# A change to a kernel

A Trainium2 kernel in Tile for eight cores. Each change is traced through the code before it is run; then its result is given, and at the end why.

## The inputs

From the reference program:

~~~python
kernel_name = 'mk_xattn_seq_d1_seqx_r2_9f31bb'
~~~

The reference program's inputs, by name, type and shape, before any split over the cores:

~~~text
x: bfloat16 [16, 512, 512]
ctx_1024: bfloat16 [16, 512, 512]
L0_xattn_wq: bfloat16 [512, 512]
L0_xattn_wk: bfloat16 [512, 512]
L0_xattn_wv: bfloat16 [512, 512]
L0_xattn_bq: bfloat16 [512]
L0_xattn_bk: bfloat16 [512]
L0_xattn_bv: bfloat16 [512]
L0_xattn_wo: bfloat16 [512, 512]
L0_xattn_bo: bfloat16 [512]
L0_xattn_ln1_g: bfloat16 [512]
L0_xattn_ln1_b: bfloat16 [512]
L0_xattn_ln2_g: bfloat16 [512]
L0_xattn_ln2_b: bfloat16 [512]
L0_xattn_w1: bfloat16 [512, 2048]
L0_xattn_b1: bfloat16 [2048]
L0_xattn_w2: bfloat16 [2048, 512]
L0_xattn_b2: bfloat16 [512]
~~~

## The kernel

This version passes the check below.

~~~python
from collections import deque
from contextlib import ExitStack
import ml_dtypes
import numpy as np
import concourse.bass as bass
import concourse.tile as tile
from concourse import mybir
from concourse.libnrt import PhysicalAddress, get_dma_mask_from_physical
from concourse.replica_groups import logical_to_physical_core_id
BF = mybir.dt.bfloat16
F32 = mybir.dt.float32
ACT = mybir.ActivationFunctionType
ALU = mybir.AluOpType
W = "L0_xattn_"
B, S, D, H, HD, FF = 2, 512, 512, 16, 32, 2048
NEG = -1e30
EPS = 1e-5
SCALE = 1.0 / 32.0 ** 0.5
SHIFT = 416.0
SUM_LO, SUM_HI = 1e-33, 1e36
def input_shard_spec():
    s = (("core_a", "core_b", "hbm"), None, None)
    return {"x": s, "ctx_1024": s}
def _tables():
    p = np.arange(128)
    t = np.zeros((128, 5 * 128 + 512), np.float32)
    t[:, 0:128] = np.eye(128)
    for r in range(4):
        for c in (128, 256):
            t[32 * r, c:c + 128] = -1.0
            t[32 * r + 27, c:c + 128] = SHIFT
        t[:, 384 + 32 * r + 27] = 1.0
        for i in range(26):
            d = p - 5 * i
            t[32 * r + 1 + i, 128:256] = np.where(d < 0, 0.0, 2.0 ** (25.0 * np.clip(d, 0, 5)))
            v = np.where((d >= 0) & (d < 5), -(2.0 ** (-25.0 * np.clip(d, 0, 4) - 10)), 0.0)
            t[:, 384 + 32 * r + 1 + i] = v
            t[32 * r + 1 + i, 512:640] = v
    t[:, 640:1152] = np.where(np.arange(512)[None, :] <= p[:, None] + 384, 0.0, NEG)
    return t.astype(ml_dtypes.bfloat16)
def _send_all(tc, every, mine, store):
    n = len(mine)
    with tc.collective(replica_groups=[list(range(8))], shared_outs=[e[:] for e in every], sems=n) as cc:
        for arm in tc.SwitchCoreId([mybir.EngineType.Pool, mybir.EngineType.SP], n=128):
            rank = arm.logical % 8
            base = arm.logical - rank
            dst = logical_to_physical_core_id(base, arm.node_id_4)
            pa = PhysicalAddress.from_phys(dst, node_id=arm.node_id_4)
            if rank == 0:
                cc.wait_entry_barrier(synchronizes=[e[:] for e in every])
                cnt = 0
                for r in range(1, 8):
                    src = logical_to_physical_core_id(base + r, arm.node_id_4)
                    cnt += get_dma_mask_from_physical(src, dst).bit_count()
                for i in range(n):
                    cc.wait_inc(cc.sems[i], cnt, acquire=[every[i][:]])
                    store(i)
            else:
                mask = get_dma_mask_from_physical(int(arm) % 128, dst)
                for i in range(n):
                    cc.remote_dma(every[i][:, rank - 1, :], mine[i][:], remote_sem=cc.sems[i],
                                  pid=pa.pnc, routing_id=pa.rid, dma_engine_mask=mask)
def kernel(tc, ins, outs):
    nc = tc.nc
    out = outs[0]
    x_in, c_in = ins["x"], ins["ctx_1024"]
    w = lambda n: ins[W + n]
    P = 128
    PE, ACTE, DVE = mybir.EngineType.PE, mybir.EngineType.Activation, mybir.EngineType.DVE
    POOL = mybir.EngineType.Pool
    with ExitStack() as st:
        def pool(name, bufs=1, **kw):
            return st.enter_context(tc.tile_pool(name=name, bufs=bufs, **kw))
        const = pool("const")
        work = pool("work", 2)
        ps_att = pool("ps_att", 3, space=bass.MemoryType.PSUM)
        ps_mm = pool("ps_mm", 2, space=bass.MemoryType.PSUM)
        PARTS = [(i, 0, D) for i in range(7)] + [(7, 0, D // 2), (7, D // 2, D // 2)]
        mine = [const.tile([P, n], BF, name=f"mine{j}") for j, (_, _, n) in enumerate(PARTS)]
        x2 = [[const.tile([P, D], F32, name=f"x2_{b}_{t}") for t in range(4)] for b in range(B)]
        wo_t = const.tile([P, 4, D], BF, name="wo")
        w1_t = const.tile([P, 4, FF], BF, name="w1")
        w2_t = const.tile([P, 16, D], BF, name="w2")
        attn_st = st.enter_context(ExitStack())
        ap_ = attn_st.enter_context(tc.tile_pool(name="attn", bufs=1))
        raw_st = attn_st.enter_context(ExitStack())
        raw = raw_st.enter_context(tc.tile_pool(name="raw", bufs=1, side="right"))
        tok = lambda ap, b: ap[b].rearrange("(t p) d -> p t d", p=P)
        kxn = lambda ap: ap.rearrange("(k p) n -> p k n", p=P)
        ctxTs = [raw.tile([P, 4, S], BF, name=f"ctxT{b}") for b in range(B)]
        x_t = [raw.tile([P, 4, D], BF, name=f"xin{b}") for b in range(B)]
        wk_t, wq_t, wv_t = (raw.tile([P, 4, D], BF, name=n) for n in ("wk", "wq", "wv"))
        consts = const.tile([P, 5 * P + 512], BF, name="consts")
        vecs = [const.tile([n, P], BF, name=f"vecs{n}") for n in (16, 24)]
        bob = const.tile([P, D], BF, name="bob")
        b2b = const.tile([P, D], BF, name="b2b")
        tab = nc.inline_tensor(_tables(), name="attn_tables")
        for half, names in enumerate(((("ln1_g", 4), ("ln1_b", 4), ("bq", 4), ("bv", 4)),
                                      (("ln2_g", 4), ("ln2_b", 4), ("b1", 16)))):
            row = 0
            for n, r in names:
                nc.gpsimd.dma_start(out=vecs[half][row:row + r, :], in_=w(n).rearrange("(r p) -> r p", p=P))
                row += r
        half = lambda t, ap, h: nc.scalar.dma_start(out=t[0][:, 2 * h:2 * h + 2, :], in_=tok(ap, 0)[:, 2 * h:2 * h + 2, :])
        cols = lambda t, n, h, q=nc.sync: q.dma_start(out=t[:, :, 256 * h:256 * h + 256],
                                                      in_=kxn(w(n))[:, :, 256 * h:256 * h + 256])
        nc.sync.dma_start_transpose(out=ctxTs[0][:], in_=c_in[0])
        cols(wk_t, "wk", 0, nc.scalar)
        half(x_t, x_in, 0)
        cols(wk_t, "wk", 1, nc.scalar)
        half(x_t, x_in, 1)
        nc.sync.dma_start(out=consts[:, 0:P], in_=tab[:, 0:P])
        nc.sync.dma_start(out=wv_t[:], in_=kxn(w("wv")))
        cols(wq_t, "wq", 0)
        nc.sync.dma_start(out=consts[:, P:], in_=tab[:, P:])
        cols(wq_t, "wq", 1)
        nc.sync.dma_start(out=x_t[1][:], in_=tok(x_in, 1))
        nc.sync.dma_start_transpose(out=ctxTs[1][:], in_=c_in[1])
        nc.sync.dma_start(out=wo_t[:], in_=kxn(w("wo")))
        nc.sync.dma_start(out=bob[:], in_=w("bo")[:].partition_broadcast(P))
        nc.sync.dma_start(out=b2b[:], in_=w("b2")[:].partition_broadcast(P))
        nc.sync.dma_start(out=w1_t[:], in_=kxn(w("w1")))
        nc.sync.dma_start(out=w2_t[:], in_=kxn(w("w2")))
        ident, umask, negsel, vcols, vT = (consts[:, i * P:(i + 1) * P] for i in range(5))
        cmask = consts[:, 5 * P:5 * P + 512]
        mhalf = const.tile([P, 1], F32, name="mhalf")
        nc.gpsimd.memset(mhalf[:], -0.5)
        negc = const.tile([P, 1], F32, name="negc")
        nc.gpsimd.memset(negc[:], -SHIFT * SCALE)
        warm = const.tile([P, 1], F32, name="warm")
        nc.scalar.activation(out=warm[:], in_=negc[:], func=ACT.Exp)
        vt = [ap_.tile([P, 4, H, HD + 1], BF, name=f"v{b}") for b in range(B)]
        for b in range(B):
            nc.gpsimd.memset(vt[b][:, :, :, HD:HD + 1], 1.0)
        mx = [const.tile([P, P], BF, name=f"mx{i}") for i in range(2)]
        fb = attn_st.enter_context(tc.tile_pool(name="exact", bufs=1))
        mxs = fb.tile([P, 4, P], BF, name="mxs")
        vec = [const.tile([P, n], F32, name=f"vec{n}") for n in (16, 24)]
        V_G1, V_B1, V_BQ, V_BV, V_G2, V_B2, V_FF = 0, 4, 8, 12, 16, 20, 24
        vcol = lambda base, i: vec[base // 16][:, base % 16 + i:base % 16 + i + 1]
        recs = [const.tile([P, 8, 8], F32, name=f"recs{b}") for b in range(B)]
        kTs = [ap_.tile([P, 4, S], BF, name=f"kT{b}") for b in range(B)]
        qTs = [ap_.tile([P, 4, S], BF, name=f"qT{b}") for b in range(B)]
        oTs = [const.tile([P, 4, S], BF, name=f"oT{b}") for b in range(B)]
        kT, qT, oT = ([[t[:, g, :] for g in range(4)] for t in ts] for ts in (kTs, qTs, oTs))
        def ln_stats(src):
            s6 = work.tile([P, 6], F32, name="s6", bufs=4)
            mv = work.tile([P, 2], F32, name="mv", bufs=4)
            nc.vector.bn_stats(out=s6[:], in_=src)
            nc.vector.bn_aggr(out=mv[:], in_=s6[:])
            rstd = work.tile([P, 1], F32, name="rstd", bufs=4)
            nc.vector.tensor_scalar(out=rstd[:], in0=mv[:, 1:2], scalar1=EPS, scalar2=None, op0=ALU.add)
            nc.gpsimd.tensor_tensor(out=rstd[:], in0=rstd[:], in1=mhalf[:], op=ALU.pow)
            return mv[:], rstd[:]
        def ln_apply(src, dst, stats, eng):
            mv, rstd = stats
            if eng is nc.vector:
                eng.tensor_scalar(out=dst, in0=src, scalar1=mv[:, 0:1], scalar2=rstd, op0=ALU.subtract, op1=ALU.mult)
                return
            nmr = work.tile([P, 1], F32, name="nmr", bufs=4)
            nc.vector.scalar_tensor_tensor(out=nmr[:], in0=mv[:, 0:1], scalar=-1.0, in1=rstd,
                                           op0=ALU.mult, op1=ALU.mult)
            affine(eng, dst, src, rstd, nmr[:])
        def att_bf():
            return ps_att.tile([P, 2048], BF, name="att")
        def transpose4(srcs, ps=None):
            ps = ps or ps_mm.tile([P, 1024], BF, name="mm")
            for t, s in enumerate(srcs):
                nc.tensor.transpose(ps[:, t * P:(t + 1) * P], s, ident)
            return ps[:, 0:len(srcs) * P]
        def affine(eng, dst, src, scale, bias):
            if eng is nc.scalar:
                nc.scalar.activation(out=dst, in_=src, func=ACT.Identity, scale=scale, bias=bias)
            else:
                eng.tensor_scalar(out=dst, in0=src, scalar1=scale, scalar2=bias, op0=ALU.mult, op1=ALU.add)
        def copy(eng, dst, src):
            if eng is nc.scalar:
                nc.scalar.copy(out=dst, in_=src)
            else:
                eng.tensor_copy(out=dst, in_=src)
        ctxT = [[ctxTs[b][:, c, :] for c in range(4)] for b in range(B)]
        xT = [[raw.tile([P, S], BF, name=f"xT{c}", bufs=2) for c in range(4)] for b in range(B)]
        ctxC = raw.tile([P, 4, S], BF, name="ctxC")
        cmean = raw.tile([P, 4], F32, name="cmean")
        def center_ctx1():
            nc.vector.tensor_reduce(out=cmean[:], in_=ctxTs[1][:, :, 0:P], axis=mybir.AxisListType.X, op=ALU.add)
            nc.gpsimd.tensor_scalar(out=cmean[:], in0=cmean[:], scalar1=-1.0 / P, scalar2=None, op0=ALU.mult)
            for c in range(4):
                nc.gpsimd.tensor_scalar(out=ctxC[:, c, :], in0=ctxTs[1][:, c, :], scalar1=cmean[:, c:c + 1],
                                        scalar2=None, op0=ALU.add)
        xr = raw.tile([P, 4, S], BF, name="xr")
        xn = [[raw.tile([P, D], BF, name=f"xn{t}", bufs=1) for t in range(4)] for b in range(B)]
        mv4, ve4, nm4 = ([work.tile([P, n], F32, name=f"{m}{b}", bufs=1) for b in range(B)]
                         for m, n in (("mv4", 8), ("ve4", 4), ("nm4", 4)))
        def ln_x_stats(b, t):
            s6 = work.tile([P, 6], F32, name="s6", bufs=4)
            nc.vector.bn_stats(out=s6[:], in_=x_t[b][:, t, :])
            nc.vector.bn_aggr(out=mv4[b][:, 2 * t:2 * t + 2], in_=s6[:])
        def ln_x_scale(b):
            mv = mv4[b][:].rearrange("p (t s) -> p t s", s=2)
            nc.vector.tensor_scalar(out=ve4[b][:], in0=mv[:, :, 1], scalar1=EPS, scalar2=None, op0=ALU.add)
            nc.gpsimd.tensor_tensor(out=ve4[b][:], in0=ve4[b][:], in1=mhalf[:].to_broadcast([P, 4]), op=ALU.pow)
            nc.gpsimd.tensor_scalar(out=nm4[b][:], in0=mv[:, :, 0], scalar1=-1.0, scalar2=None, op0=ALU.mult)
            nc.gpsimd.tensor_tensor(out=nm4[b][:], in0=nm4[b][:], in1=ve4[b][:], op=ALU.mult)
        def ln_x_apply(b, t, eng):
            if eng is nc.vector:
                ln_apply(x_t[b][:, t, :], xn[b][t][:], (mv4[b][:, 2 * t:2 * t + 2], ve4[b][:, t:t + 1]), eng)
            else:
                affine(eng, xn[b][t][:], x_t[b][:, t, :], ve4[b][:, t:t + 1], nm4[b][:, t:t + 1])
        def ln_x1():
            ln_x_scale(1)
            for t in range(4):
                ln_x_apply(1, t, nc.gpsimd)
                nc.sync.dma_start_transpose(out=xr[:, :, t * P:(t + 1) * P], in_=xn[1][t][:])
        def finish_x1():
            for c in range(4):
                affine(nc.gpsimd, xT[1][c][:], xr[:, c, :], vcol(V_G1, c), vcol(V_B1, c))
            for b in range(B):
                for t in range(4):
                    nc.gpsimd.tensor_tensor(out=x2[b][t][:], in0=x_t[b][:, t, :], in1=bob[:], op=ALU.add)
        def tr_x(b, c, eng, ps=None):
            ps = transpose4([xn[b][t][:, c * P:(c + 1) * P] for t in range(4)], ps)
            affine(eng, xT[b][c][:], ps, vcol(V_G1, c), vcol(V_B1, c))
        def att_bank():
            return ps_att.tile([P, 2, 512], F32, name="att")[:, 0, :]
        def gemm(lhs, rhs, n=4, ps=None):
            ps = ps or ps_mm.tile([P, 512], F32, name="mm")
            for k in range(n):
                nc.tensor.matmul(ps[:], lhsT=lhs(k), rhs=rhs(k), start=k == 0, stop=k == n - 1)
            return ps
        def proj_k(b, g, eng=nc.vector, ps=None):
            ps = gemm(lambda k: wk_t[:, k, g * P:(g + 1) * P], lambda k: ctxC[:, k, :] if b else ctxT[b][k], ps=ps)
            if b:
                copy(eng, kT[b][g], ps[:])
                return
            jk = work.tile([P, P], BF, name="jk")
            km = work.tile([P, 1], F32, name="km")
            nc.vector.tensor_scalar(out=jk[:], in0=ps[:, 0:P], scalar1=-1.0 / P, scalar2=0.0, op0=ALU.mult, op1=ALU.add,
                                    accum_out=km[:])
            eng.activation(out=kT[b][g], in_=ps[:], func=ACT.Identity, bias=km[:], scale=1.0)
        def proj_q(b, g, eng=nc.vector, ps=None):
            ps = gemm(lambda k: wq_t[:, k, g * P:(g + 1) * P], lambda k: xT[b][k][:], ps=ps)
            if eng is nc.scalar:
                eng.activation(out=qT[b][g], in_=ps[:], func=ACT.Identity, bias=vcol(V_BQ, g), scale=1.0)
            else:
                eng.tensor_scalar(out=qT[b][g], in0=ps[:], scalar1=vcol(V_BQ, g), scalar2=None, op0=ALU.add)
        def proj_v(b, t, eng=nc.vector, ps=None):
            ps = gemm(lambda k: ctxT[b][k][:, t * P:(t + 1) * P], lambda k: wv_t[:, k, :], ps=ps)
            copy(eng, vt[b][:, t, :, 0:HD], ps[:].rearrange("p (h e) -> p h e", h=H))
        rows = [slice(32 * r, 32 * r + 32) for r in range(4)]
        N_OF = [512, 384, 256, 128]
        def att_tiles():
            return [ps_att.tile([P, 2, 512], F32, name="att") for _ in range(2)]
        def scores(ps, off, k, q, kt):
            for r in range(4):
                nc.tensor.matmul(ps[r // 2][:, r % 2, off:off + N_OF[kt]], lhsT=k[rows[r], kt * P:(kt + 1) * P],
                                 rhs=q[rows[r], kt * P:S], start=True, stop=False)
        def first_scores(ps, off, b, g):
            for r in range(4):
                nc.tensor.matmul(ps[r // 2][:, r % 2, off:off + P], lhsT=qT[b][g][rows[r], 0:P],
                                 rhs=kT[b][g][rows[r], 0:P], start=True, stop=False)
            for r in range(4):
                nc.tensor.matmul(ps[r // 2][:, r % 2, off:off + P], lhsT=vT[rows[r], :], rhs=umask[rows[r], :],
                                 start=False, stop=True)
            for pr in range(2):
                nc.vector.tensor_reduce(out=mx[g % 2][:].rearrange("p (r c) -> p r c", r=4)[:, 2 * pr:2 * pr + 2, 0:1],
                                        in_=ps[pr][:, :, off:off + P], axis=mybir.AxisListType.X, op=ALU.max)
        def wall(ps, off, rhs, stop=True):
            for r in range(4):
                nc.tensor.matmul(ps[r // 2][:, r % 2, off:off + P], lhsT=umask[rows[r], :], rhs=rhs[rows[r], :],
                                 start=False, stop=stop)
        def expo(ps, n, name):
            pt = ap_.tile([P, 4, n], BF, name=name, bufs=2)
            exp_into(pt, ps, n)
            return pt
        def exp_into(pt, ps, n):
            for pr in range(2):
                nc.scalar.activation(out=pt[:, 2 * pr:2 * pr + 2, :], in_=ps[pr][:, :, 0:n], func=ACT.Exp,
                                     scale=SCALE, bias=negc[:])
        quads = [(b, g) for b in range(B) for g in range(4)]
        kq = lambda G: (kT[quads[G][0]][quads[G][1]], qT[quads[G][0]][quads[G][1]])
        pts = [[None] * 3 for _ in quads]
        mTs = [None] * 8
        osb = [None] * 8
        def max_T(G, ps=None):
            if ps is None:
                ps = ps_mm.tile([P, 1024], BF, name="mm")
                nc.tensor.transpose(ps[:, S:S + P], mx[G % 2][:], ident)
            mTs[G] = work.tile([P, P], BF, name="mT")
            nc.vector.tensor_copy(out=mTs[G][:], in_=ps[:, S:S + P])
        def sec_first(G):
            ps = att_tiles()
            first_scores(ps, 0, *quads[G])
        def sec_a(G):
            ps = att_tiles()
            scores(ps, 0, *kq(G), 0)
            wall(ps, 0, mTs[G])
            pts[G][0] = expo(ps, 512, "ptA")
        def sec_b(G):
            ps = att_tiles()
            scores(ps, 0, *kq(G), 1)
            wall(ps, 0, vT)
            if G + 1 < 8:
                first_scores(ps, 384, *quads[G + 1])
            pts[G][1] = expo(ps, 384, "ptB")
        def sec_c(G):
            ps = att_tiles()
            scores(ps, 0, *kq(G), 2)
            wall(ps, 0, vT)
            scores(ps, 256, *kq(G), 3)
            wall(ps, 256, vT)
            pts[G][2] = expo(ps, 384, "ptC")
        def pt_block(p, r, qt, kt):
            if kt < 2:
                return p[kt][:, r, (qt - kt) * P:(qt - kt + 1) * P]
            return p[2][:, r, (qt - 2) * P:(qt - 1) * P] if kt == 2 else p[2][:, r, 256:384]
        def pv(v, p, ob, half, rec, ps=None):
            ps = ps or ps_mm.tile([P, 2, 4, HD + 1], F32, name="mm")
            for q2 in range(2):
                qt = 2 * half + q2
                for r in range(4):
                    for kt in range(qt + 1):
                        nc.tensor.matmul(ps[:, q2, r, :], lhsT=pt_block(p, r, qt, kt), rhs=v(kt, r),
                                         start=kt == 0, stop=kt == qt)
            pv_ = ps[:].rearrange("p a b e -> p (a b) e")
            nc.vector.reciprocal(out=rec, in_=pv_[:, :, HD])
            nc.vector.tensor_tensor(out=ob[:, 2 * half:2 * half + 2, :].rearrange("p a (h e) -> p (a h) e", h=4),
                                    in0=pv_[:, :, 0:HD], in1=rec.unsqueeze(2).to_broadcast([P, 8, HD]), op=ALU.mult)
        def do_pv(G, half, ps=None):
            b, g = quads[G]
            if half == 0:
                osb[G] = ap_.tile([P, 4, P], BF, name="osb", bufs=2)
            pv(lambda kt, r: vt[b][:, kt, 4 * g + r, :], pts[G], osb[G], half, recs[b][:, 2 * g + half, :], ps)
        def out_T(dst, bias, ob, ps=None):
            ps = transpose4([ob[:, t, :] for t in range(4)], ps)
            nc.vector.tensor_scalar(out=dst, in0=ps, scalar1=bias, scalar2=None, op0=ALU.add)
        def do_out_T(G, nxt=None):
            b, g = quads[G]
            ps = att_bf() if nxt is None else ps_mm.tile([P, 1024], BF, name="mm")
            for t in range(4):
                nc.tensor.transpose(ps[:, t * P:(t + 1) * P], osb[G][:, t, :], ident)
            if nxt is not None:
                nc.tensor.transpose(ps[:, S:S + P], mx[nxt % 2][:], ident)
                max_T(nxt, ps)
            nc.vector.tensor_scalar(out=oT[b][g], in0=ps[:, 0:S], scalar1=vcol(V_BV, g), scalar2=None, op0=ALU.add)
        def exact_quad(b, g):
            kx = fb.tile([P, S], BF, name="kx")
            qx = fb.tile([P, S], BF, name="qx")
            vx = fb.tile([P, 4, 4, HD + 1], BF, name="vx")
            bx = fb.tile([P, 1], F32, name="bx")
            ox = fb.tile([P, S], BF, name="ox")
            nc.vector.tensor_copy(out=kx[:], in_=kTs[b][:, bass.ds(g, 1), :].rearrange("p a s -> p (a s)"))
            nc.vector.tensor_copy(out=qx[:], in_=qTs[b][:, bass.ds(g, 1), :].rearrange("p a s -> p (a s)"))
            nc.vector.tensor_copy(out=vx[:], in_=vt[b][:, :, bass.ds(4 * g, 4), :])
            nc.vector.tensor_copy(out=bx[:], in_=vec[0][:, bass.ds(V_BV + g, 1)])
            for qt in range(4):
                n = (qt + 1) * P
                ps = att_tiles()
                for r in range(4):
                    nc.tensor.matmul(ps[r // 2][:, r % 2, 0:n], lhsT=qx[rows[r], qt * P:(qt + 1) * P],
                                     rhs=kx[rows[r], 0:n], start=True, stop=True)
                for r in range(4):
                    jl = fb.tile([P, 512], BF, name="jl")
                    nc.vector.tensor_tensor_reduce(
                        out=jl[:, 0:n], in0=ps[r // 2][:, r % 2, 0:n], in1=cmask[:, 384 - qt * P:384 - qt * P + n],
                        scale=1.0, scalar=-3e38, op0=ALU.add, op1=ALU.max, accum_out=mxs[:, qt, 32 * r:32 * r + 1])
            mT = fb.tile([P, S], BF, name="mTs")
            nc.vector.tensor_copy(out=mT[:], in_=transpose4([mxs[:, t, :] for t in range(4)], att_bf()))
            p = []
            for kts in ((0,), (1,), (2, 3)):
                ps = att_tiles()
                off = 0
                for kt in kts:
                    scores(ps, off, kx, qx, kt)
                    wall(ps, off, mT[:, kt * P:(kt + 1) * P], stop=kt == 3)
                    if kt < 3:
                        for r in range(4):
                            nc.tensor.matmul(ps[r // 2][:, r % 2, off + P:off + N_OF[kt]], lhsT=negsel[rows[r], :],
                                             rhs=mT[rows[r], (kt + 1) * P:S], start=False, stop=True)
                    off += N_OF[kt]
                pt = fb.tile([P, 4, off], BF, name=f"px{kts[0]}")
                exp_into(pt, ps, off)
                p.append(pt)
            ob = fb.tile([P, 4, P], BF, name="obx")
            for half in range(2):
                rec = fb.tile([P, 8], F32, name="recx")
                pv(lambda kt, r: vx[:, kt, r, :], p, ob, half, rec[:],
                   ps_att.tile([P, 2, 4, HD + 1], F32, name="att"))
            out_T(ox[:], bx[:], ob, att_bf())
            nc.vector.tensor_copy(out=oTs[b][:, bass.ds(g, 1), :].rearrange("p a s -> p (a s)"), in_=ox[:])
        def flag(b):
            r = recs[b][:].rearrange("p a b -> p (a b)")
            t1 = work.tile([P, 64], F32, name="t1", bufs=1)
            t2 = work.tile([P, 64], F32, name="t2", bufs=1)
            bad = work.tile([P, 1], F32, name="bad", bufs=1)
            nc.vector.tensor_scalar(out=t1[:], in0=r, scalar1=1.0 / SUM_HI, scalar2=None, op0=ALU.is_lt)
            nc.vector.scalar_tensor_tensor(out=t2[:], in0=r, scalar=1.0 / SUM_LO, in1=t1[:], op0=ALU.is_gt, op1=ALU.add,
                                           accum_out=bad[:])
            return bad
        def flag_sum(bad):
            fl = work.tile([1, 1], mybir.dt.int32, name="fl")
            total = work.tile([1, 1], F32, name="total")
            nc.gpsimd.tensor_reduce(out=total[:], in_=bad[:], axis=mybir.AxisListType.C, op=ALU.add)
            nc.gpsimd.tensor_copy(fl[:], total[:])
            return fl
        def fallback(b, fl):
            v = nc.values_load(fl[0:1, 0:1], min_val=0, max_val=128 * 64)
            with tc.If(v != 0, preferred_fallthrough_block=False, name=f"exact{b}"):
                with tc.For_i(0, 4, 1) as g:
                    exact_quad(b, g)
        hT = [[const.tile([P, S], BF, name=f"hT{c}", bufs=1) for c in range(4)] for b in range(B)]
        hn = [None, None]
        stats = {}
        def ln2_apply(b, t):
            ln_apply(x2[b][t][:], hn[b][t][:], stats[b, t], (nc.scalar if t < 3 else nc.vector) if b else nc.gpsimd)
        def out_proj(b, t):
            if t == 0:
                hn[b] = [work.tile([P, D], BF, name="h", bufs=4) for _ in range(4)]
            ps = gemm(lambda g: oTs[b][:, g, t * P:(t + 1) * P], lambda g: wo_t[:, g, :], ps=att_bank() if b else None)
            nc.vector.tensor_tensor(out=x2[b][t][:], in0=ps[:], in1=x2[b][t][:], op=ALU.add)
            stats[b, t] = ln_stats(x2[b][t][:])
            if t:
                ln2_apply(b, t - 1)
        def tr_h(b, c, eng, ps=None):
            ps = transpose4([hn[b][t][:, c * P:(c + 1) * P] for t in range(4)], ps)
            affine(eng, hT[b][c][:], ps, vcol(V_G2, c), vcol(V_B2, c))
        def add_b2(b, c):
            nc.gpsimd.tensor_tensor(out=x2[b][c][:], in0=x2[b][c][:], in1=b2b[:], op=ALU.add)
        gts = [[None] * 16 for _ in range(B)]
        def ffn1(b, f):
            ps = gemm(lambda c: w1_t[:, c, f * P:(f + 1) * P], lambda c: hT[b][c][:], ps=att_bank() if b and f % 2 else None)
            gf = late.tile([P, S], BF, name="gf", bufs=20)
            nc.scalar.activation(out=gf[:], in_=ps[:], func=ACT.Gelu, bias=vcol(V_FF, f), scale=1.0)
            gts[b][f] = gf
        acc = {}
        def ffn2(b, t, part):
            if part == 0:
                acc[b, t] = ps_mm.tile([P, 512], F32, name="mm")
            ps = acc[b, t]
            for f in range(4 * part, 4 * part + 4):
                nc.tensor.matmul(ps[:], lhsT=gts[b][f][:, t * P:(t + 1) * P], rhs=w2_t[:, f, :],
                                 start=f == 0, stop=f == 15)
            if part == 3:
                nc.vector.tensor_tensor(out=mine[b * 4 + t][:], in0=ps[:], in1=x2[b][t][:], op=ALU.add)
        UNITS = {"k": proj_k, "q": proj_q, "v": proj_v, "o": out_proj}
        second = deque((0, t, p) for t in range(4) for p in range(4))
        def run(units):
            for u in units.split():
                if u == "f":
                    ffn2(*second.popleft())
                else:
                    UNITS[u[0]](int(u[1]), int(u[2]))
        with tc.manual_schedule(engines={PE, ACTE, DVE, POOL}):
            def load_vec(h, n):
                vps = ps_mm.tile([P, 1024], BF, name="mm")
                nc.tensor.transpose(vps[:, 0:n], vecs[h][:], ident[0:n, 0:n])
                nc.vector.tensor_copy(out=vec[h][:], in_=vps[:, 0:n])
            dz = work.tile([P, 512], BF, name="dz", bufs=1)
            nc.vector.memset(dz[:], 0.0)
            dps = ps_mm.tile([P, 512], F32, name="mm")
            for _ in range(12):
                nc.tensor.matmul(dps[:], lhsT=dz[:, 0:P], rhs=dz[:], start=True, stop=True)
            for t in range(2):
                ln_x_stats(0, t)
            proj_k(0, 0, nc.scalar)
            ln_x_stats(0, 2)
            proj_k(0, 1, nc.scalar, att_bank())
            ln_x_stats(0, 3)
            ln_x_scale(0)
            proj_k(0, 2, nc.scalar, att_bank())
            for t in range(4):
                ln_x_apply(0, t, nc.vector)
            proj_k(0, 3, nc.scalar)
            load_vec(0, 16)
            proj_v(0, 0, nc.scalar, att_bank())
            tr_x(0, 0, nc.vector, att_bf())
            tr_x(0, 1, nc.vector, att_bf())
            proj_v(0, 1, nc.scalar)
            tr_x(0, 2, nc.vector, att_bf())
            tr_x(0, 3, nc.vector, att_bf())
            for t in mx:
                nc.gpsimd.tensor_copy(t[:], vcols)
            load_vec(1, 24)
            proj_q(0, 0)
            proj_v(0, 2, nc.scalar)
            sec_first(0)
            proj_v(0, 3, nc.scalar)
            max_T(0)
            for q in range(4):
                nc.gpsimd.tensor_copy(mxs[:, q, :], vcols)
            def part_a(G, units):
                sec_a(G)
                run(units)
                if G:
                    do_pv(G - 1, 1)
            def part_b(G, units):
                sec_b(G)
                run(units)
            def part_c(G, units):
                sec_c(G)
                if G:
                    do_out_T(G - 1, G + 1 if G < 7 else None)
                else:
                    max_T(1)
                run(units)
                do_pv(G, 0)
            center_ctx1()
            ln_x_stats(1, 0)
            part_a(0, "q01")
            ln_x_stats(1, 1)
            part_b(0, "q02")
            ln_x_stats(1, 2)
            part_c(0, "k10")
            ln_x_stats(1, 3)
            ln_x1()
            part_a(1, "q03")
            part_b(1, "v10")
            part_c(1, "k11")
            finish_x1()
            part_a(2, "v11")
            part_b(2, "k12")
            part_c(2, "q10")
            part_a(3, "k13")
            part_b(3, "v12")
            part_c(3, "q11")
            part_a(4, "v13")
            fl = flag_sum(flag(0))
            part_b(4, "q12")
            part_c(4, "")
            fallback(0, fl)
            run("o00 o01")
            part_a(5, "o02")
            part_b(5, "o03")
            part_c(5, "q13")
            part_a(6, "")
            ln2_apply(0, 3)
            raw_st.close()
            late = st.enter_context(tc.tile_pool(name="late", bufs=1, side="right", reuse_waits="tile"))
            for c in range(4):
                tr_h(0, c, nc.scalar if c % 2 else nc.vector, att_bf() if c == 1 else None)
            for c in range(4):
                add_b2(0, c)
            for f in range(16):
                ffn1(0, f)
            part_b(6, "f f")
            part_c(6, "f")
            part_a(7, "f")
            part_b(7, "f")
            part_c(7, "f")
            run("f")
            do_pv(7, 1, ps_att.tile([P, 2, 4, HD + 1], F32, name="att"))
            fl = flag_sum(flag(1))
            run("f")
            do_out_T(7)
            run("f f f")
            fallback(1, fl)
            run("o10 f o11 f o12 f o13")
            ln2_apply(1, 3)
            run("f f")
            assert not second
            attn_st.close()
            land = st.enter_context(tc.tile_pool(name="land", bufs=1, reuse_waits="tile"))
            every = [land.tile([P, 7, n], BF, name=f"every{j}") for j, (_, _, n) in enumerate(PARTS)]
            for c in range(4):
                tr_h(1, c, nc.scalar if c % 2 else nc.vector, att_bf())
            for c in range(4):
                add_b2(1, c)
            for f in range(16):
                ffn1(1, f)
            for t in range(3):
                for p in range(4):
                    ffn2(1, t, p)
            for j in (7, 8):
                _, lo, n = PARTS[j]
                ps = ps_mm.tile([P, 512], F32, name="mm")
                for f in range(16):
                    nc.tensor.matmul(ps[:, 0:n], lhsT=gts[1][f][:, 3 * P:4 * P], rhs=w2_t[:, f, lo:lo + n],
                                     start=f == 0, stop=f == 15)
                nc.vector.tensor_tensor(out=mine[j][:], in0=ps[:, 0:n], in1=x2[1][3][:, lo:lo + n], op=ALU.add)
        ov = out.rearrange("(r b) (t p) d -> b t p r d", b=B, p=P)
        def store(j):
            i, lo, n = PARTS[j]
            o = ov[i // 4, i % 4][:, :, lo:lo + n]
            nc.sync.dma_start(out=o[:, 0:1, :], in_=mine[j][:].unsqueeze(1))
            nc.sync.dma_start(out=o[:, 1:8, :], in_=every[j][:])
        _send_all(tc, every, mine, store)
~~~

## The check

Each version is built for the chip and then run in the instruction-level simulator with its race detector on. The run must end, and the outputs must be finite and agree with the reference within bounds. A version can fail by a data race, a semaphore race, a deadlock, NaN or inf, wrong values, a read of memory that it has not written, or a refusal by the build. The simulator fills memory that was never written with NaN and refuses most reads of bytes that still belong to an earlier tile. Tile gives a tile its slot at its first write; tiles of one tag take their slots in the order in which the code first writes them, while other ready work may be reordered; a deadlock over slots is found when the kernel is built.

## Change 1, to the kernel above

~~~diff
--- before.py
+++ after.py
@@ -123,8 +123,6 @@
         nc.sync.dma_start(out=w2_t[:], in_=kxn(w("w2")))
         ident, umask, negsel, vcols, vT = (consts[:, i * P:(i + 1) * P] for i in range(5))
         cmask = consts[:, 5 * P:5 * P + 512]
-        mhalf = const.tile([P, 1], F32, name="mhalf")
-        nc.gpsimd.memset(mhalf[:], -0.5)
         negc = const.tile([P, 1], F32, name="negc")
         nc.gpsimd.memset(negc[:], -SHIFT * SCALE)
         warm = const.tile([P, 1], F32, name="warm")
@@ -149,17 +147,17 @@
             nc.vector.bn_stats(out=s6[:], in_=src)
             nc.vector.bn_aggr(out=mv[:], in_=s6[:])
             rstd = work.tile([P, 1], F32, name="rstd", bufs=4)
-            nc.vector.tensor_scalar(out=rstd[:], in0=mv[:, 1:2], scalar1=EPS, scalar2=None, op0=ALU.add)
-            nc.gpsimd.tensor_tensor(out=rstd[:], in0=rstd[:], in1=mhalf[:], op=ALU.pow)
+            rsqrt(rstd[:], mv[:, 1:2])
             return mv[:], rstd[:]
+        def rsqrt(dst, var):
+            nc.gpsimd.tensor_scalar(out=dst, in0=var, scalar1=EPS, scalar2=-0.5, op0=ALU.add, op1=ALU.pow)
         def ln_apply(src, dst, stats, eng):
             mv, rstd = stats
-            if eng is nc.vector:
+            if eng is not nc.scalar:
                 eng.tensor_scalar(out=dst, in0=src, scalar1=mv[:, 0:1], scalar2=rstd, op0=ALU.subtract, op1=ALU.mult)
                 return
             nmr = work.tile([P, 1], F32, name="nmr", bufs=4)
-            nc.vector.scalar_tensor_tensor(out=nmr[:], in0=mv[:, 0:1], scalar=-1.0, in1=rstd,
-                                           op0=ALU.mult, op1=ALU.mult)
+            nc.gpsimd.tensor_scalar(out=nmr[:], in0=mv[:, 0:1], scalar1=rstd, scalar2=-1.0, op0=ALU.mult, op1=ALU.mult)
             affine(eng, dst, src, rstd, nmr[:])
         def att_bf():
             return ps_att.tile([P, 2048], BF, name="att")
@@ -190,23 +188,17 @@
                                         scalar2=None, op0=ALU.add)
         xr = raw.tile([P, 4, S], BF, name="xr")
         xn = [[raw.tile([P, D], BF, name=f"xn{t}", bufs=1) for t in range(4)] for b in range(B)]
-        mv4, ve4, nm4 = ([work.tile([P, n], F32, name=f"{m}{b}", bufs=1) for b in range(B)]
-                         for m, n in (("mv4", 8), ("ve4", 4), ("nm4", 4)))
+        mv4, ve4 = ([work.tile([P, n], F32, name=f"{m}{b}", bufs=1) for b in range(B)]
+                         for m, n in (("mv4", 8), ("ve4", 4)))
         def ln_x_stats(b, t):
             s6 = work.tile([P, 6], F32, name="s6", bufs=4)
             nc.vector.bn_stats(out=s6[:], in_=x_t[b][:, t, :])
             nc.vector.bn_aggr(out=mv4[b][:, 2 * t:2 * t + 2], in_=s6[:])
         def ln_x_scale(b):
             mv = mv4[b][:].rearrange("p (t s) -> p t s", s=2)
-            nc.vector.tensor_scalar(out=ve4[b][:], in0=mv[:, :, 1], scalar1=EPS, scalar2=None, op0=ALU.add)
-            nc.gpsimd.tensor_tensor(out=ve4[b][:], in0=ve4[b][:], in1=mhalf[:].to_broadcast([P, 4]), op=ALU.pow)
-            nc.gpsimd.tensor_scalar(out=nm4[b][:], in0=mv[:, :, 0], scalar1=-1.0, scalar2=None, op0=ALU.mult)
-            nc.gpsimd.tensor_tensor(out=nm4[b][:], in0=nm4[b][:], in1=ve4[b][:], op=ALU.mult)
+            rsqrt(ve4[b][:], mv[:, :, 1])
         def ln_x_apply(b, t, eng):
-            if eng is nc.vector:
-                ln_apply(x_t[b][:, t, :], xn[b][t][:], (mv4[b][:, 2 * t:2 * t + 2], ve4[b][:, t:t + 1]), eng)
-            else:
-                affine(eng, xn[b][t][:], x_t[b][:, t, :], ve4[b][:, t:t + 1], nm4[b][:, t:t + 1])
+            ln_apply(x_t[b][:, t, :], xn[b][t][:], (mv4[b][:, 2 * t:2 * t + 2], ve4[b][:, t:t + 1]), eng)
         def ln_x1():
             ln_x_scale(1)
             for t in range(4):
@@ -411,16 +403,15 @@
         hT = [[const.tile([P, S], BF, name=f"hT{c}", bufs=1) for c in range(4)] for b in range(B)]
         hn = [None, None]
         stats = {}
-        def ln2_apply(b, t):
-            ln_apply(x2[b][t][:], hn[b][t][:], stats[b, t], (nc.scalar if t < 3 else nc.vector) if b else nc.gpsimd)
+        def ln2_stats(b, t):
+            stats[b, t] = ln_stats(x2[b][t][:])
+        def ln2_apply(b, t, eng):
+            ln_apply(x2[b][t][:], hn[b][t][:], stats[b, t], eng)
         def out_proj(b, t):
             if t == 0:
                 hn[b] = [work.tile([P, D], BF, name="h", bufs=4) for _ in range(4)]
             ps = gemm(lambda g: oTs[b][:, g, t * P:(t + 1) * P], lambda g: wo_t[:, g, :], ps=att_bank() if b else None)
             nc.vector.tensor_tensor(out=x2[b][t][:], in0=ps[:], in1=x2[b][t][:], op=ALU.add)
-            stats[b, t] = ln_stats(x2[b][t][:])
-            if t:
-                ln2_apply(b, t - 1)
         def tr_h(b, c, eng, ps=None):
             ps = transpose4([hn[b][t][:, c * P:(c + 1) * P] for t in range(4)], ps)
             affine(eng, hT[b][c][:], ps, vcol(V_G2, c), vcol(V_B2, c))
@@ -442,7 +433,7 @@
                                  start=f == 0, stop=f == 15)
             if part == 3:
                 nc.vector.tensor_tensor(out=mine[b * 4 + t][:], in0=ps[:], in1=x2[b][t][:], op=ALU.add)
-        UNITS = {"k": proj_k, "q": proj_q, "v": proj_v, "o": out_proj}
+        UNITS = {"k": proj_k, "q": proj_q, "v": proj_v, "o": out_proj, "s": ln2_stats}
         second = deque((0, t, p) for t in range(4) for p in range(4))
         def run(units):
             for u in units.split():
@@ -488,11 +479,12 @@
             max_T(0)
             for q in range(4):
                 nc.gpsimd.tensor_copy(mxs[:, q, :], vcols)
-            def part_a(G, units):
+            def part_a(G, units, after=""):
                 sec_a(G)
                 run(units)
                 if G:
                     do_pv(G - 1, 1)
+                run(after)
             def part_b(G, units):
                 sec_b(G)
                 run(units)
@@ -510,14 +502,14 @@
             ln_x_stats(1, 1)
             part_b(0, "q02")
             ln_x_stats(1, 2)
-            part_c(0, "k10")
+            part_c(0, "v10")
             ln_x_stats(1, 3)
             ln_x1()
             part_a(1, "q03")
-            part_b(1, "v10")
-            part_c(1, "k11")
+            part_b(1, "v11")
+            part_c(1, "k10")
             finish_x1()
-            part_a(2, "v11")
+            part_a(2, "k11")
             part_b(2, "k12")
             part_c(2, "q10")
             part_a(3, "k13")
@@ -528,12 +520,18 @@
             part_b(4, "q12")
             part_c(4, "")
             fallback(0, fl)
-            run("o00 o01")
-            part_a(5, "o02")
-            part_b(5, "o03")
-            part_c(5, "q13")
+            run("o00 o01 s00")
+            ln2_apply(0, 0, nc.gpsimd)
+            part_a(5, "o02", "s01")
+            ln2_apply(0, 1, nc.gpsimd)
+            part_b(5, "o03 s02")
+            sec_c(5)
+            do_out_T(4, 6)
+            run("q13 s03")
+            ln2_apply(0, 2, nc.gpsimd)
+            do_pv(5, 0)
             part_a(6, "")
-            ln2_apply(0, 3)
+            ln2_apply(0, 3, nc.vector)
             raw_st.close()
             late = st.enter_context(tc.tile_pool(name="late", bufs=1, side="right", reuse_waits="tile"))
             for c in range(4):
@@ -554,8 +552,13 @@
             do_out_T(7)
             run("f f f")
             fallback(1, fl)
-            run("o10 f o11 f o12 f o13")
-            ln2_apply(1, 3)
+            run("o10 s10 f o11 s11")
+            ln2_apply(1, 0, nc.scalar)
+            run("f o12 s12")
+            ln2_apply(1, 1, nc.scalar)
+            run("f o13 s13")
+            ln2_apply(1, 2, nc.scalar)
+            ln2_apply(1, 3, nc.vector)
             run("f f")
             assert not second
             attn_st.close()
~~~

### Trace

1. The diff, hunk by hunk.
 - `mhalf` and its gpsimd memset are removed.
 - `ln_stats` calls a new `rsqrt`, one gpsimd `tensor_scalar` (add EPS, pow -0.5) in place of a DVE add and a gpsimd pow. `ln_apply` takes the subtract/mult form for every engine but ACT, and `nmr` moves from DVE to gpsimd.
 - `nm4` is removed, `ln_x_scale` becomes one `rsqrt` on [P, 4], and `ln_x_apply` always goes through `ln_apply`.
 - `out_proj` loses its stats and apply. `ln2_stats` and `ln2_apply(b, t, eng)` are separate, and "s" joins `UNITS`.
 - `part_a` gets `after`.
 - Units are reordered: v10, v11 move earlier and k10, k11 later.
 - Batch 0's out projection is rescheduled, with part_c(5) written out by hand.
 - Batch 1's out projection is rescheduled.

2. Names. `mhalf` was read in `ln_stats` and `ln_x_scale` only, and both reads are gone. `nm4` was read in `ln_x_scale` and the old else branch of `ln_x_apply`, both gone. `rsqrt` is defined after `ln_stats`, but `ln_stats` is first called from "s00", well after the closure variable is bound. `affine` is likewise bound by then. No name is left dangling.

3. Is `tensor_scalar(out=dst, in0=var, scalar1=EPS, scalar2=-0.5, op0=ALU.add, op1=ALU.pow)` legal on gpsimd? Operands are F32 in SBUF: `mv[:, 1:2]` and `rstd`, or `mv[:, :, 1]` (4 elements, step 2) and `ve4`. The kernel already uses gpsimd `tensor_scalar` with two ops (`affine(nc.gpsimd, ...)`) and gpsimd `ALU.pow` in a `tensor_tensor`. The Trainium skill gives no list of gpsimd ALU operations per form, so the combination rests on those two printed uses. The value is (var + 1e-5)^-0.5 as before. Variance plus EPS is positive, so no NaN arises.

4. Arithmetic of `ln_apply` on gpsimd. It was x·rstd + (-mean·rstd) and becomes (x − mean)·rstd, with two [P, 1] F32 pointer scalars from SBUF. Both share a dtype, and the affine path also passed two pointers. For `ln_x_apply(1, t, nc.gpsimd)` the slices are `mv4[1][:, 2t:2t+2]`, of which column 0 is the mean, and `ve4[1][:, t:t+1]`. bn_aggr writes mean then variance, matching `mv[:, :, 1]` as variance. `nmr` is mean·rstd·(-1), equal to the old value. PSUM is not among gpsimd's new operands: x2, x_t, mv, rstd and ve4 are all SBUF, so the memory page's ban on gpsimd in PSUM is respected.

5. Could consecutive gpsimd instructions read stale bytes? The Trainium skill's GPSIMD engine page warns about reads of partitions that a different core wrote. Here `rsqrt` then `ln_apply`, and `rsqrt` then `nmr`, are elementwise on identical partitions, so each core reads its own 16; the tracked tile dependency also covers the pair.

6. Units v and k. New order: v10 in part_c(0), v11 in part_b(1), k10 in part_c(1), k11 in part_a(2); then k12, q10, k13, v12, q11, v13, q12 as before. Does any consumer come first?
 - `kT[1][0]` is first read by `first_scores` of quad 4 in sec_b(3); k10 and q10 (part_c(2)) are earlier.
 - Quad 5 is first read in sec_b(4); k11 (part_a(2)) and q11 (part_c(3)) are earlier.
 - Quad 6 is read in sec_b(5): k12 (part_b(2)) and q12 (part_b(4)) are earlier.
 - Quad 7 is read in sec_b(6): k13, and q13 run before part_a(6).
 - `vt[1]` is read in do_pv(4, 0) in part_c(4): v13 ran in part_a(4).
 v10 reads `ctxTs[1]` and `wv_t`, both filled by sync DMAs with no dependence on the attention. k10 formerly needed the same transpose through ctxC. Every reader follows its writer.

7. PSUM slots with the swapped units. Both proj_k(1, ·) and proj_v take one `ps_mm` "mm" tile and evacuate on DVE through `copy`. In part_c(0): max_T(1) takes one, v10 the next, do_pv(0, 0) the next, each freed by DVE in order. The tile sequence is the same as with k10. No held accumulator exists there, because ffn2 begins at part_b(6). No slot cycle.

8. The hand-written part_c(5). `part_c(G)` is sec_c, `do_out_T(G - 1, G + 1 if G < 7 else None)`, run, do_pv(G, 0). For G = 5 this is sec_c(5), do_out_T(4, 6), run("q13 ..."), do_pv(5, 0). The new lines match, with "s03" and an apply inserted. `mx[6 % 2]` was filled by sec_b(5)'s first_scores, before do_out_T(4, 6). Intact.

9. Batch 0 order: o00, o01, s00, apply 0; part_a(5) with o02, do_pv(4, 1), s01; apply 1; o03, s02; q13, s03; apply 2; part_a(6); apply 3 on DVE. Each stat follows its out_proj: s02 after o02 in part_a(5), s03 after o03 in part_b(5). Each apply follows its stat. `hn[0]` is made in o00, before apply 0. h tiles 0, 1, 2, 3 are first written in that order, and tr_h(0, ·) comes after all four. `add_b2(0, c)` overwrites x2 after every apply has read it, a WAR that Tile tracks. "s01".split gives int 0, int 1, so the unit indexing is right; an empty `after` runs nothing.

10. Small tags with bufs 4: s6, mv, rstd, nmr. Batch 0 takes rstd slots 0 to 3; batch 1's s10 takes slot 0 again, whose last reader is `ln2_apply(0, 0)`, already earlier on gpsimd. s13 takes the slot read by DVE's `ln2_apply(0, 3)`, issued before raw_st closes. Could gpsimd and DVE wait on each other? DVE's apply 3 waits for gpsimd's rsqrt from s03, which waits only for bn_aggr issued earlier on DVE. All edges point backwards in code order, so manual order yields no cycle.

11. Batch 1: o10 s10 f o11 s11, apply 0 on ACT, f o12 s12, apply 1, f o13 s13, apply 2, apply 3 on DVE. `nmr` waits for rstd on the same engine; ACT then waits for gpsimd, gpsimd for DVE bn_aggr, DVE for PE's o1t. PE's following "f" reads gts[0], written by ACT's Gelu of ffn1(0, ·) far earlier, so PE does not wait on those ACT applies. The out_proj banks are ps_att tiles freed by the DVE add. h slots for batch 1 reuse those released by tr_h(0, ·), already issued.

12. Count of "f": 2+1+1+1+1+1+1+3 = 11 before fallback(1), then three in the split runs, then two: 16. `assert not second` holds, and each `acc` is opened and closed with the same positions relative to out_proj.

13. Raw closure. Last raw reads are q13's wq_t and xT[1], before part_a(6), hence before `raw_st.close()`. `x_t` and `xn` were read in finish_x1 and earlier. The later k10 and k11 reads of ctxC also precede it. Space only shrinks: `mhalf` and `nm4` are gone and no tile is added.

14. Weighing. No fault found. The riskiest new access is the fused gpsimd add/pow that writes `rstd` and `ve4`; `rsqrt(ve4[b][:], mv[:, :, 1])` uses matching [P, 4] operands in SBUF, and the order is closed by tracked tile dependencies. What remains open is the builder's view of pow as a second scalar op on gpsimd. The forecast is a pass.

Verdict before the run: it passes the check (chance of passing: 92 in 100).

### Result

The version was refused by the build.

~~~text
AssertionError: tensor_scalar on nc.gpsimd: op0=add and op1=pow must each be one of bypass, add, subtract, mult, max, min, is_equal, is_gt, is_ge, is_le, is_lt, the Pool engine's TENSOR_SCALAR op set (neuron-cc: NCC_IXCG966 "Instruction engine check failed (Pool)"; a bit-vector op pair is a Vector-engine-only form there, NCC_IBIR766). not_equal and the bit-vector ops run on nc.vector.tensor_scalar; divide, pow, mod and abs_max on neither engine's tensor_scalar
~~~

## Trying a fix

The message refuses a `tensor_scalar` on `nc.gpsimd` with op0=add and op1=pow: each op must be in Pool's TENSOR_SCALAR set, and pow is in neither engine's. The only such pair is in `rsqrt`, which change 1 added and which both `ln_stats` and `ln_x_scale` call. Step 3 inferred the form from `pow` in a gpsimd `tensor_tensor`, which is another instruction. The repair keeps the add as `tensor_scalar` and puts the power back into `tensor_tensor`, against a tensor of -0.5. That needs `mhalf` again, now four columns wide so that one slice serves both widths. Moving to the Vector engine would not help, since its `tensor_scalar` lacks pow too. The other new gpsimd pairs, subtract with mult and mult with mult, are in the printed set.

~~~diff
--- before.py
+++ after.py
@@ -124,4 +124,6 @@
         ident, umask, negsel, vcols, vT = (consts[:, i * P:(i + 1) * P] for i in range(5))
         cmask = consts[:, 5 * P:5 * P + 512]
+        mhalf = const.tile([P, 4], F32, name="mhalf")
+        nc.gpsimd.memset(mhalf[:], -0.5)
         negc = const.tile([P, 1], F32, name="negc")
         nc.gpsimd.memset(negc[:], -SHIFT * SCALE)
@@ -150,6 +152,7 @@
             rsqrt(rstd[:], mv[:, 1:2])
             return mv[:], rstd[:]
-        def rsqrt(dst, var):
-            nc.gpsimd.tensor_scalar(out=dst, in0=var, scalar1=EPS, scalar2=-0.5, op0=ALU.add, op1=ALU.pow)
+        def rsqrt(dst, var, n=1):
+            nc.gpsimd.tensor_scalar(out=dst, in0=var, scalar1=EPS, scalar2=None, op0=ALU.add)
+            nc.gpsimd.tensor_tensor(out=dst, in0=dst, in1=mhalf[:, 0:n], op=ALU.pow)
         def ln_apply(src, dst, stats, eng):
             mv, rstd = stats
@@ -197,5 +200,5 @@
         def ln_x_scale(b):
             mv = mv4[b][:].rearrange("p (t s) -> p t s", s=2)
-            rsqrt(ve4[b][:], mv[:, :, 1])
+            rsqrt(ve4[b][:], mv[:, :, 1], 4)
         def ln_x_apply(b, t, eng):
             ln_apply(x_t[b][:, t, :], xn[b][t][:], (mv4[b][:, 2 * t:2 * t + 2], ve4[b][:, t:t + 1]), eng)
~~~

The add is a single-op gpsimd `tensor_scalar`, and the power is again the `tensor_tensor` form of the passing kernel, with shapes [P, 1] or [P, 4] on both inputs. `mhalf` takes 16 bytes per partition, while `nm4` is gone. The add moves no wait forward. The build stopped early, so the reordered units and the `nmr` line, with a pointer and an immediate scalar on gpsimd, are still untested; their order traces clean, so a pass is likely. Chance of passing: 88 in 100.

The patched version passed the check.

The run confirms that the split `rsqrt` builds and that the reordered units, the subtract/mult form and the `nmr` line pass with it; the patched version was not run on a chip. The patch cures the fault. It gives up the single-instruction `rsqrt` and the removal of `mhalf`, while the EPS add stays on gpsimd as the change wanted. A `mhalf` of one column with `to_broadcast([P, 4])`, as in the kernel before the change, is another way to supply the operand.

## Why change 1 failed

The rule comes from the message: Pool's `tensor_scalar` accepts a short set of ops, and each of its two ops is tested against that set by itself. An op that gpsimd accepts in a `tensor_tensor` gains nothing from that in another form. Before the change these lines were safe because the power ran only as a gpsimd `tensor_tensor` against `mhalf`, with the EPS add as a separate `nc.vector.tensor_scalar`.

On a chip. The build refuses this version, so no program exists and nothing reaches a chip.

The trace in hindsight. Step 3 went wrong. It took "gpsimd `tensor_scalar` with two ops (`affine(nc.gpsimd, ...)`)" and "gpsimd `ALU.pow` in a `tensor_tensor`" as together allowing `pow` as the second op of a `tensor_scalar`. Step 14 named this very point as open, yet the forecast stood at 92.

The printed kernel gave a strong hint: both places that need a power read one constant tile, `mhalf`, through `tensor_tensor`, with `mhalf[:].to_broadcast([P, 4])` in `ln_x_scale`, where a scalar -0.5 would have been simpler. No `tensor_scalar` of that kernel uses `pow` on any engine. The hint does not prove the rule; the op set itself is printed only in the message.

Step 13's "no tile is added" is right for change 1; the patched version brings back one small tile, `mhalf`. Step 12's count of 16 also holds, and the patched version's pass agrees with the unit order traced in steps 6 to 11.

To carry over. When a change fuses two instructions into one, check each ALU op against that engine's set for the new instruction form: `pow` accepted by gpsimd `tensor_tensor` is refused by gpsimd `tensor_scalar`. A constant tile kept where a scalar would do is a reason to suspect such a limit.
